# Attention value product moved to four column tiles of the tensor array, with a transpose back before normalisation

A Trainium2 kernel in raw Bass, reviewed for correctness before it was run.

## The reference

~~~python
import numpy as np
import jax
import jax.numpy as jnp
def _softmax(x, axis=-1):
    return jax.nn.softmax(x, axis=axis)
def _gelu(x):
    return jax.nn.gelu(x, approximate=True)
def _silu(x):
    return jax.nn.silu(x)
def _sigmoid(x):
    return jax.nn.sigmoid(x)
def _layernorm(x, axis=-1, eps=1e-05):
    m = jnp.mean(x, axis=axis, keepdims=True)
    v = jnp.var(x, axis=axis, keepdims=True)
    return (x - m) / jnp.sqrt(v + eps)
def _scatter_add(tgt, idx, src, axis=0):
    return tgt.at[idx].add(src)
def _segment_sum(src, seg, n):
    return jax.ops.segment_sum(src, seg, n)
kernel_name = 'mk_xattn_ffn_d2_seqx_r4_6aefb0'
def setup_inputs(seed: int=0):
    np.random.seed(seed)
    _w = jnp.asarray
    def _rec_inputs():
        import jax
        import jax.numpy as jnp
        _rk = jax.random.key(seed)
        x = -0.0002928 + 1 * jax.random.normal(jax.random.fold_in(_rk, 1), (8, 112, 256), jnp.float32)
        _lenS = 112 - jax.random.randint(jax.random.fold_in(_rk, 7), (8,), 0, max(1, 112 // 4) + 1, jnp.int32)
        _lenS2 = 375 - jax.random.randint(jax.random.fold_in(_rk, 8), (8,), 0, max(1, 375 // 4) + 1, jnp.int32)
        _ctx_1024P = jax.random.normal(jax.random.fold_in(_rk, 11), (8, 16, 256), jnp.float32)
        _ctx_1024c = jax.random.dirichlet(jax.random.fold_in(_rk, 511), 0.3 * jnp.ones((16,), jnp.float32), (8, 375))
        _ctx_1024t = jnp.einsum('bsk,bkd->bsd', _ctx_1024c, _ctx_1024P)
        _ctx_1024t = _ctx_1024t * jax.lax.rsqrt(jnp.mean(jnp.square(_ctx_1024t)) + 1e-12) * 0.953939
        ctx_1024 = -1.39393e-06 + 0.999914 * (_ctx_1024t + 0.3 * jax.random.normal(jax.random.fold_in(_rk, 611), (8, 375, 256), jnp.float32))
        _validS = jnp.arange(112)[None, :] < _lenS[:, None]
        _validS2 = jnp.arange(375)[None, :] < _lenS2[:, None]
        _causal = jnp.tril(jnp.ones((112, 112), dtype=bool))
        mask_SxS2_fk0 = jnp.where(jnp.broadcast_to(_validS2[0:1, :], (112, 375)), -1000000000.0, 0.0).astype(jnp.float32)
        return (x, ctx_1024, mask_SxS2_fk0)
    x, ctx_1024, mask_SxS2_fk0 = _rec_inputs()
    def _L0_xattn_setup():
        import jax, jax.numpy as jnp
        import numpy as np
        EMBED_DIM = 256
        NUM_HEADS = 16
        HEAD_DIM = EMBED_DIM // NUM_HEADS
        SCALE = HEAD_DIM ** (-0.5)
        key = jax.random.key(seed)
        ks = jax.random.split(key, 8)
        B, Nq, Nkv, C = (2, 512, 512, EMBED_DIM)
        s = C ** (-0.5)
        return {'q': jax.random.normal(ks[0], (B, Nq, C), dtype=jnp.float32), 'kv': jax.random.normal(ks[1], (B, Nkv, C), dtype=jnp.float32), 'w_q': jax.random.normal(ks[2], (C, C), dtype=jnp.float32) * s, 'b_q': jnp.zeros((C,), dtype=jnp.float32), 'w_kv': jax.random.normal(ks[3], (C, 2 * C), dtype=jnp.float32) * s, 'b_kv': jnp.zeros((2 * C,), dtype=jnp.float32), 'w_out': jax.random.normal(ks[4], (C, C), dtype=jnp.float32) * s, 'b_out': jnp.zeros((C,), dtype=jnp.float32)}
    _L0_xattn_all = _L0_xattn_setup()
    _L0_xattn_in = {k: v for k, v in _L0_xattn_all.items() if k in ('w_q', 'b_q', 'w_kv', 'b_kv', 'w_out', 'b_out')}
    del _L0_xattn_all
    def _L0_ffn_setup():
        import jax, jax.numpy as jnp
        import numpy as np
        import math
        MAX_NORM = 0.95
        CURVATURE = 1.0
        TOP_K = 2
        EPS = 1e-07
        def _project_to_ball(x):
            norm = jnp.clip(jnp.linalg.norm(x, axis=-1, keepdims=True), EPS, None)
            scale = jnp.where(norm > MAX_NORM, MAX_NORM / norm, jnp.ones_like(norm))
            return x * scale
        key = jax.random.key(seed)
        ks = jax.random.split(key, 8)
        B, N, D, E, F = (2, 512, 256, 8, 1024)
        x = jax.random.normal(ks[0], (B, N, D), dtype=jnp.float32)
        c = jax.random.normal(ks[1], (E, D), dtype=jnp.float32)
        centroids = c / jnp.linalg.norm(c, axis=-1, keepdims=True) * 0.5
        Wp = jax.random.normal(ks[2], (D, D), dtype=jnp.float32) * 0.02
        bp = jnp.zeros((D,), dtype=jnp.float32)
        W1 = jax.random.normal(ks[3], (E, D, F), dtype=jnp.float32) * 0.02
        b1 = jnp.zeros((E, F), dtype=jnp.float32)
        W2 = jax.random.normal(ks[4], (E, F, D), dtype=jnp.float32) * 0.02
        b2 = jnp.zeros((E, D), dtype=jnp.float32)
        return {'x': x, 'centroids': centroids, 'Wp': Wp, 'bp': bp, 'W1': W1, 'b1': b1, 'W2': W2, 'b2': b2}
    _L0_ffn_all = _L0_ffn_setup()
    _L0_ffn_in = {k: v for k, v in _L0_ffn_all.items() if k in ('centroids', 'Wp', 'bp', 'W1', 'b1', 'W2', 'b2')}
    del _L0_ffn_all
    def _L1_xattn_setup():
        import jax, jax.numpy as jnp
        import numpy as np
        B, S, D, H = (2, 512, 256, 16)
        A = D // H
        NEG = -1000000000.0
        key = jax.random.key(seed)
        ks = jax.random.split(key, 5)
        std = 1.0 / np.sqrt(D)
        query = jax.random.normal(ks[0], (B, S, D), dtype=jnp.float32)
        context = jax.random.normal(ks[1], (B, S, D), dtype=jnp.float32)
        Wq = jax.random.normal(ks[2], (D, D), dtype=jnp.float32) * std
        Wkv = jax.random.normal(ks[3], (2 * D, D), dtype=jnp.float32) * std
        Wout = jax.random.normal(ks[4], (D, D), dtype=jnp.float32) * std
        mask = jnp.where(jnp.tril(jnp.ones((S, S), dtype=bool)), 0.0, NEG).astype(jnp.float32)
        return {'query': query, 'context': context, 'Wq': Wq, 'Wkv': Wkv, 'Wout': Wout, 'mask': mask}
    _L1_xattn_all = _L1_xattn_setup()
    _L1_xattn_in = {k: v for k, v in _L1_xattn_all.items() if k in ('Wq', 'Wkv', 'Wout')}
    del _L1_xattn_all
    def _L1_ffn_setup():
        import jax, jax.numpy as jnp
        import numpy as np
        B, S, D_MODEL, D_HIDDEN = (4, 512, 256, 1024)
        def act_quant(x):
            scale = 127.0 / jnp.clip(jnp.max(jnp.abs(x), axis=-1, keepdims=True), 1e-05)
            return jnp.clip(jnp.round(x * scale), -128, 127) / scale
        def weight_quant(w):
            scale = 1.0 / jnp.clip(jnp.mean(jnp.abs(w)), 1e-05)
            return jnp.clip(jnp.round(w * scale), -1, 1) / scale
        def bit_linear(x, w):
            xq = x + jax.lax.stop_gradient(act_quant(x) - x)
            wq = w + jax.lax.stop_gradient(weight_quant(w) - w)
            return jnp.einsum('bsd,hd->bsh', xq, wq)
        def depthwise_conv1d(x_bcl, w, b):
            y = jax.lax.conv_general_dilated(x_bcl, w, window_strides=(1,), padding=[(1, 1)], dimension_numbers=('NCH', 'OIH', 'NCH'), feature_group_count=x_bcl.shape[1])
            return y + b[None, :, None]
        key = jax.random.key(seed)
        ks = jax.random.split(key, 5)
        lim1 = 1.0 / np.sqrt(D_MODEL)
        lim2 = 1.0 / np.sqrt(D_HIDDEN)
        limc = 1.0 / np.sqrt(3.0)
        return {'x': jax.random.normal(ks[0], (B, S, D_MODEL), dtype=jnp.float32), 'w1': jax.random.uniform(ks[1], (D_HIDDEN, D_MODEL), jnp.float32, -lim1, lim1), 'conv_w': jax.random.uniform(ks[2], (D_HIDDEN, 1, 3), jnp.float32, -limc, limc), 'conv_b': jax.random.uniform(ks[3], (D_HIDDEN,), jnp.float32, -limc, limc), 'w2': jax.random.uniform(ks[4], (D_MODEL, D_HIDDEN), jnp.float32, -lim2, lim2)}
    _L1_ffn_all = _L1_ffn_setup()
    _L1_ffn_in = {k: v for k, v in _L1_ffn_all.items() if k in ('w1', 'conv_w', 'conv_b', 'w2')}
    del _L1_ffn_all
    return {'x': x, 'ctx_1024': ctx_1024, 'mask_SxS2_fk0': mask_SxS2_fk0, 'L0_xattn_w_q': _L0_xattn_in['w_q'], 'L0_xattn_b_q': _L0_xattn_in['b_q'], 'L0_xattn_w_kv': _L0_xattn_in['w_kv'], 'L0_xattn_b_kv': _L0_xattn_in['b_kv'], 'L0_xattn_w_out': _L0_xattn_in['w_out'], 'L0_xattn_b_out': _L0_xattn_in['b_out'], 'L0_ffn_centroids': _L0_ffn_in['centroids'], 'L0_ffn_Wp': _L0_ffn_in['Wp'], 'L0_ffn_bp': _L0_ffn_in['bp'], 'L0_ffn_W1': _L0_ffn_in['W1'], 'L0_ffn_b1': _L0_ffn_in['b1'], 'L0_ffn_W2': _L0_ffn_in['W2'], 'L0_ffn_b2': _L0_ffn_in['b2'], 'L1_xattn_Wq': _L1_xattn_in['Wq'], 'L1_xattn_Wkv': _L1_xattn_in['Wkv'], 'L1_xattn_Wout': _L1_xattn_in['Wout'], 'L1_ffn_w1': _L1_ffn_in['w1'], 'L1_ffn_conv_w': _L1_ffn_in['conv_w'], 'L1_ffn_conv_b': _L1_ffn_in['conv_b'], 'L1_ffn_w2': _L1_ffn_in['w2']}
def reference(x, ctx_1024, mask_SxS2_fk0, L0_xattn_w_q, L0_xattn_b_q, L0_xattn_w_kv, L0_xattn_b_kv, L0_xattn_w_out, L0_xattn_b_out, L0_ffn_centroids, L0_ffn_Wp, L0_ffn_bp, L0_ffn_W1, L0_ffn_b1, L0_ffn_W2, L0_ffn_b2, L1_xattn_Wq, L1_xattn_Wkv, L1_xattn_Wout, L1_ffn_w1, L1_ffn_conv_w, L1_ffn_conv_b, L1_ffn_w2):
    import jax
    import jax.numpy as jnp
    def _L0_xattn_ref(q, kv, w_q, b_q, w_kv, b_kv, w_out, b_out):
        import jax, jax.numpy as jnp
        import numpy as np
        EMBED_DIM = 256
        NUM_HEADS = 16
        HEAD_DIM = EMBED_DIM // NUM_HEADS
        SCALE = HEAD_DIM ** (-0.5)
        B, Nq, C = q.shape
        _, Nkv, _ = kv.shape
        H, D = (NUM_HEADS, HEAD_DIM)
        qp = (q @ w_q + b_q).reshape(B, Nq, H, D).transpose(0, 2, 1, 3)
        kvp = (kv @ w_kv + b_kv).reshape(B, Nkv, 2, H, D).transpose(2, 0, 3, 1, 4)
        kp, vp = (kvp[0], kvp[1])
        attn = jnp.einsum('bhqd,bhkd->bhqk', qp, kp) * SCALE
        attn = jax.nn.softmax(attn, axis=-1)
        out = jnp.einsum('bhqk,bhkd->bhqd', attn, vp)
        out = out.transpose(0, 2, 1, 3).reshape(B, Nq, C)
        return out @ w_out + b_out
    def _L0_ffn_ref(x, centroids, Wp, bp, W1, b1, W2, b2):
        import jax, jax.numpy as jnp
        import numpy as np
        import math
        MAX_NORM = 0.95
        CURVATURE = 1.0
        TOP_K = 2
        EPS = 1e-07
        def _project_to_ball(x):
            norm = jnp.clip(jnp.linalg.norm(x, axis=-1, keepdims=True), EPS, None)
            scale = jnp.where(norm > MAX_NORM, MAX_NORM / norm, jnp.ones_like(norm))
            return x * scale
        B, N, D = x.shape
        E = centroids.shape[0]
        x_hyper = _project_to_ball(x @ Wp + bp)
        c_proj = _project_to_ball(centroids)
        x_norm_sq = jnp.sum(x_hyper * x_hyper, axis=-1)
        c_norm_sq = jnp.sum(c_proj * c_proj, axis=-1)
        x_norm_sq = jnp.clip(x_norm_sq, None, 0.99)
        c_norm_sq = jnp.clip(c_norm_sq, None, 0.99)
        dot = jnp.einsum('bnd,ed->bne', x_hyper, c_proj)
        diff_sq = jnp.maximum(x_norm_sq[..., None] + c_norm_sq - 2.0 * dot, 0.0)
        denom = (1.0 - x_norm_sq)[..., None] * (1.0 - c_norm_sq) + EPS
        arg = jnp.clip(1.0 + 2.0 * diff_sq / denom, 1.0 + EPS, None)
        dist = jnp.arccosh(arg)
        routing_logits = -dist / math.sqrt(CURVATURE)
        top_v, top_i = jax.lax.top_k(routing_logits, TOP_K)
        top_w = jax.nn.softmax(top_v, axis=-1)
        comb = jnp.sum(jax.nn.one_hot(top_i, E, dtype=x.dtype) * top_w[..., None], axis=2)
        h = jax.nn.gelu(jnp.einsum('bnd,edf->bnef', x, W1) + b1, approximate=False)
        y = jnp.einsum('bnef,efd->bned', h, W2) + b2
        out = jnp.einsum('bne,bned->bnd', comb, y)
        return out
    def _L1_xattn_ref(query, context, Wq, Wkv, Wout, mask):
        import jax, jax.numpy as jnp
        import numpy as np
        B, S, D, H = (2, 512, 256, 16)
        A = D // H
        NEG = -1000000000.0
        b, q_len, d = query.shape
        c_len = context.shape[1]
        h, a = (H, A)
        scale = 1.0 / np.sqrt(d)
        q = query @ Wq.T
        kv = context @ Wkv.T
        k, v = jnp.split(kv, 2, axis=-1)
        q = q.reshape(b, q_len, h, a)
        k = k.reshape(b, c_len, h, a)
        v = v.reshape(b, c_len, h, a)
        scores = jnp.einsum('bqha,bkha->bqkh', q, k)
        scores = scores + mask[None, :, :, None]
        attn = jax.nn.softmax(scores * scale, axis=2)
        out = jnp.einsum('bqkh,bkha->bqha', attn, v).reshape(b, q_len, d)
        return out @ Wout.T
    def _L1_ffn_ref(x, w1, conv_w, conv_b, w2):
        import jax, jax.numpy as jnp
        import numpy as np
        B, S, D_MODEL, D_HIDDEN = (4, 512, 256, 1024)
        def act_quant(x):
            scale = 127.0 / jnp.clip(jnp.max(jnp.abs(x), axis=-1, keepdims=True), 1e-05)
            return jnp.clip(jnp.round(x * scale), -128, 127) / scale
        def weight_quant(w):
            scale = 1.0 / jnp.clip(jnp.mean(jnp.abs(w)), 1e-05)
            return jnp.clip(jnp.round(w * scale), -1, 1) / scale
        def bit_linear(x, w):
            xq = x + jax.lax.stop_gradient(act_quant(x) - x)
            wq = w + jax.lax.stop_gradient(weight_quant(w) - w)
            return jnp.einsum('bsd,hd->bsh', xq, wq)
        def depthwise_conv1d(x_bcl, w, b):
            y = jax.lax.conv_general_dilated(x_bcl, w, window_strides=(1,), padding=[(1, 1)], dimension_numbers=('NCH', 'OIH', 'NCH'), feature_group_count=x_bcl.shape[1])
            return y + b[None, :, None]
        h = bit_linear(x, w1)
        h = depthwise_conv1d(h.transpose(0, 2, 1), conv_w, conv_b)
        h = h.transpose(0, 2, 1)
        h = jax.nn.silu(h)
        return bit_linear(h, w2)
    x = x + _L0_xattn_ref(_layernorm(x, axis=-1), ctx_1024, L0_xattn_w_q, L0_xattn_b_q, L0_xattn_w_kv, L0_xattn_b_kv, L0_xattn_w_out, L0_xattn_b_out)
    x = x + _L0_ffn_ref(_layernorm(x, axis=-1), L0_ffn_centroids, L0_ffn_Wp, L0_ffn_bp, L0_ffn_W1, L0_ffn_b1, L0_ffn_W2, L0_ffn_b2)
    x = x + _L1_xattn_ref(_layernorm(x, axis=-1), ctx_1024, L1_xattn_Wq, L1_xattn_Wkv, L1_xattn_Wout, mask_SxS2_fk0)
    x = x + _L1_ffn_ref(_layernorm(x, axis=-1), L1_ffn_w1, L1_ffn_conv_w, L1_ffn_conv_b, L1_ffn_w2)
    return x
_drawn_inputs = setup_inputs
def setup_inputs(seed=0):
    import zlib
    import numpy as np
    out = dict(_drawn_inputs(seed))
    spreads = {'L0_xattn_b_q': (0.0, 0.387),
     'L0_xattn_b_kv': (0.0, 0.1),
     'L0_xattn_b_out': (0.0, 0.1),
     'L0_ffn_bp': (0.0, 0.1),
     'L0_ffn_b1': (0.0, 0.404),
     'L0_ffn_b2': (0.0, 0.1)}
    factors = {}
    for name, (base, spread) in spreads.items():
        noise = np.random.default_rng([zlib.crc32(name.encode()), seed]).standard_normal(out[name].shape)
        drawn = base * np.exp(spread * noise) if base else spread * noise
        out[name] = jnp.asarray(drawn.astype(out[name].dtype))
    for name, factor in factors.items():
        out[name] = (out[name] * factor).astype(out[name].dtype)
    return out
~~~

## The kernel before

This version passed the check below.

Parts that the change does not touch are left out, as marked.

~~~python
import concourse.bass as bass
from concourse import mybir
from contextlib import ExitStack
F32 = mybir.dt.float32
F32R = mybir.dt.float32r
BF16 = mybir.dt.bfloat16
ALU = mybir.AluOpType
ACT = mybir.ActivationFunctionType
AX = mybir.AxisListType
B, S, D = 8, 112, 256
H, DH = 16, 16
SK = 375
SKP = SK + 1
KC, KP = 3, 125
T = B * S
DC = D // 128
HALF = T // 2
HP = H // 2
NS = 3 * DH
NSM = NS + 2
E, F = 8, 1024
FC = F // 128
LN_EPS = 1e-5
AV0, E0, O0, X0, Y0, R0 = 2, 2, 1, 1, 1, 2
GROUPS = 4
def head_of(group, n):
    return 4 * (group // 2) + n, group % 2
class Batch:
# ... lines 29 to 46 left out
def xattn_ffn_kernel(nc, x, ctx, mask, w_q0, b_q0, w_kv0, b_kv0, w_out0, b_out0, centroids, w_p, b_p,
# ... lines 48 to 50 left out
    def sb(name, shape, dt=F32):
        return scope[-1].enter_context(nc.sbuf_tensor(name, shape, dt))
    def pb(name, shape=(128, 512), dt=F32):
        return scope[-1].enter_context(nc.psum_tensor(name, list(shape), dt))
    phase_sems = []
    def sem(name):
        phase_sems.append(nc.alloc_semaphore(name))
# ... lines 58 to 63 left out
    q_dram = nc.dram_tensor("q_parts", (2, D, B, S), F32)
    k_dram = [nc.dram_tensor(f"k_parts{j}", (2, D, SKP), F32) for j in range(2)]
    with main:
# ... lines 67 to 74 left out
        with setup:
# ... lines 76 to 79 left out
            with nc.Block() as block:
# ... lines 81 to 85 left out
                def _(pool):
                    nc.gpsimd.memset(ident[:], 0.0).then_inc(id_zero, 1)
                    nc.gpsimd.memset(ones[:], 1.0).then_inc(id_zero, 1)
                    pool.wait_ge(id_zero, 1)
# ... lines 90 to 92 left out
                def _(dve):
                    dve.wait_ge(id_done, 1)
                    for n in range(4):
                        nc.vector.tensor_copy(ident_r[:, n * S:(n + 1) * S], ident[:, 0:S]).then_inc(idr_done, 1)
        end_phase()
        def layer_norm(tag, squares):
# ... lines 99 to 109 left out
            def dve_steps(dve, link):
                link(nc.vector.tensor_reduce(sums[:], x_sb[:], AX.X, ALU.add))
                link(nc.vector.tensor_scalar(sums[:], sums[:], 1.0 / D, None, ALU.mult))
                nc.vector.tensor_tensor(xn[:], x_sb[:], wide(sums), ALU.subtract).then_inc(centred, 1)
                dve.wait_ge(squared, 1)
                link(nc.vector.tensor_reduce(var[:], squares, AX.X, ALU.add))
# ... lines 116 to 126 left out
        def chain(name):
            s = sem(name)
            n = [0]
            def bind(eng):
                def link(ins):
                    n[0] += 1
                    ins.then_inc(s, 1)
                    eng.wait_ge(s, n[0])
                return link
            return bind
        def queries(tag, loads, transposed, bias_q):
            st = ExitStack()
            scope.append(st)
            with st:
# ... lines 141 to 163 left out
                with nc.Block() as block:
# ... lines 165 to 176 left out
                    def _(act):
                        ln_act(act)
                        if transposed:
                            for n in range(8):
                                act.wait_ge(wt_ps, n + 1)
                                nc.scalar.activation(w_attn[:, n // 2, n % 2, :], banks[n % 4][:, 0:D],
                                                     ACT.Copy).then_inc(wt_out, 1)
                        for n in range(4):
                            c, half = n // 2, n % 2
                            act.wait_ge(t_ps, n + 1)
                            nc.scalar.activation(xnt[:, 0, c, half * HALF:(half + 1) * HALF],
                                                 banks[n][:, 0:HALF], ACT.Copy).then_inc(t_hi, 1)
                        if bias_q is not None:
                            act.wait_ge(bias_in, 16)
                        for n in range(4):
# ... lines 192 to 197 left out
                            else:
                                nc.scalar.activation(dst, banks[n][:, 0:HALF], ACT.Copy).then_inc(q_f, 1)
                    @block.gpsimd
                    def _(pool):
                        if transposed:
                            pool.wait_ge(wt_out, 8)
                        else:
                            pool.wait_ge(w_in, 16 * n_loads)
                        nc.gpsimd.tensor_copy(wr_attn[:, 0], w_attn[:]).then_inc(w_hi, 1)
# ... lines 207 to 229 left out
                    def _(pe):
                        if transposed:
                            pe.wait_ge(w_in, 16 * n_loads)
                            for n in range(8):
# ... lines 234 to 236 left out
                                for o in range(DC):
                                    last = nc.tensor.transpose(banks[n % 4][:, o * 128:(o + 1) * 128],
                                                               nat[:, which, o, c * 128:(c + 1) * 128], ident[:])
                                last.then_inc(wt_ps, 1)
                            pe.wait_ge(wt_out, 8)
                        pe.wait_ge(xn_ready, 1)
                        for n in range(4):
                            c, half = n // 2, n % 2
                            for b in range(4):
                                last = nc.tensor.transpose(banks[n][:, b * S:(b + 1) * S],
                                                           xn[:, 4 * half + b, c * 128:(c + 1) * 128],
                                                           ident[0:S, 0:S])
                            last.then_inc(t_ps, 1)
                        pe.wait_ge(w_lo, 1)
                        pe.wait_ge(t_lo, 4)
                        for n in range(4):
                            m, half = n // 2, n % 2
                            cols = slice(half * HALF, (half + 1) * HALF)
                            ms = slice(m * 128, (m + 1) * 128)
                            product3(nc, banks[n][:, 0:HALF],
                                     [(wr_attn[:, 0, 0, k, ms], wr_attn[:, 1, 0, k, ms]) for k in range(DC)],
                                     [(xnt[:, 0, k, cols], xnt[:, 1, k, cols]) for k in range(DC)]).then_inc(q_ps, 1)
            end_phase()
        def attention(tag, scale, bias_kv, bias_out, mask):
            st = ExitStack()
            scope.append(st)
            with st:
                ctx_sb = sb(f"{tag}_ctx", [KP, 2, KC, D])
                ct = sb(f"{tag}_ct", [128, 2, DC, SKP], F32R)
                kf = sb(f"{tag}_kf", [128, DC, SKP])
                kp = sb(f"{tag}_kp", [128, 2, DC, SKP], F32R)
                kst = sb(f"{tag}_kst", [128, 2, HP, SKP], F32R)
                qst = sb(f"{tag}_qst", [128, 2, HP, S], F32R)
                q2 = sb(f"{tag}_q2", [128, HP, S], F32R)
                vx = sb(f"{tag}_v", [KP, 2, KC, H, DH + 1])
                mx = sb(f"{tag}_mx", [S, HP, 2])
                mparts = sb(f"{tag}_mparts", [S, HP, 2, 64], F32R)
                es = sb(f"{tag}_e", [KP, 2, KC, 4 * S])
                rsum = sb(f"{tag}_rsum", [S, H])
                o_sb = sb(f"{tag}_o", [S, H, DH])
                ot = sb(f"{tag}_ot", [128, 2, DC, S], F32R)
                bk = sb(f"{tag}_bk", [128, DC])
                bv = sb(f"{tag}_bv", [KP, D])
                bo = sb(f"{tag}_bo", [1, D])
                mask_sb = sb(f"{tag}_mask", [S, SK])
                mask_r = sb(f"{tag}_mask_r", [S, 2, SK], F32R)
                masked = sb(f"{tag}_masked", [S, 2, SK])
                prep = [pb(f"{tag}_prep{i}") for i in range(2)]
                s1 = [pb(f"{tag}_s1_{i}") for i in range(2)]
                s2 = [pb(f"{tag}_s2_{i}") for i in range(2)]
                av = pb(f"{tag}_av")
                small = pb(f"{tag}_small")
                const_in = sem(f"{tag}_const_in")
                filled = sem(f"{tag}_filled")
                mask_parts = sem(f"{tag}_mask_parts")
                ctx_in = [sem(f"{tag}_ctx_in{j}") for j in range(2)]
                kst_in = [sem(f"{tag}_kst_in{j}") for j in range(2)]
                qst_in = [sem(f"{tag}_qst_in{j}") for j in range(2)]
                k_stored = sem(f"{tag}_k_stored")
                ct_ps = sem(f"{tag}_ct_ps")
                ct_hi = sem(f"{tag}_ct_hi")
                ct_lo = sem(f"{tag}_ct_lo")
                k_ps = sem(f"{tag}_k_ps")
                k_f = sem(f"{tag}_k_f")
                k_hi = sem(f"{tag}_k_hi")
                k_lo = sem(f"{tag}_k_lo")
                v_ps = sem(f"{tag}_v_ps")
                v_out = sem(f"{tag}_v_out")
                s1_ps = sem(f"{tag}_s1_ps")
                max_out = sem(f"{tag}_max_out")
                max_hi = sem(f"{tag}_max_hi")
                max_lo = sem(f"{tag}_max_lo")
                m_ps = sem(f"{tag}_m_ps")
                s2_ps = sem(f"{tag}_s2_ps")
                e_out = sem(f"{tag}_e_out")
                av_ps = sem(f"{tag}_av_ps")
                rsum_out = sem(f"{tag}_rsum_out")
                o_out = sem(f"{tag}_o_out")
                ot_ps = sem(f"{tag}_ot_ps")
                ot_hi = sem(f"{tag}_ot_hi")
                y_ps = sem(f"{tag}_y_ps")
                q2_out = sem(f"{tag}_q2_out")
                ot_lo = sem(f"{tag}_ot_lo")
                x_added = sem(f"{tag}_x_added")
                tick = sb(f"{tag}_tick", [1, 8])
                n_const = 48 if bias_kv is not None else 16
                n_fill = 4 + 4 + 3
                def half_view(tile, j, hi):
                    return tile[64 * hi:64 * hi + 64, j]
                with nc.Block() as block:
                    @block.sync
                    def _(sp):
                        if mask is not None:
                            sp.dma_start(mask_sb[:], mask).then_inc(const_in, 16)
                        else:
                            sp.dma_start(bk[:], bias_kv[0:D].rearrange("(c p) -> p c", p=128), allow_slow_non_contiguous=True).then_inc(const_in, 16)
                            sp.dma_start(bv[:], bias_kv[D:2 * D].rearrange("(o n) -> o n", o=1)
                                         .broadcast_to([KP, D])).then_inc(const_in, 16)
                            sp.dma_start(bo[:], bias_out.rearrange("(o n) -> o n", o=1)).then_inc(const_in, 16)
                        def load_ctx(b, at):
                            src = ctx[bass.ds(at, 1)].rearrange("o (c p) d -> p (o c) d", p=KP)
                            sp.dma_start(ctx_sb[:, b.parity], src).then_inc(ctx_in[b.parity], 16)
                        def load_q(b, at):
                            for hi in range(2):
                                for slot, part in enumerate((0, 0, 1)):
                                    src = q_dram[part][:, bass.ds(at, 1), :]
                                    src = src.rearrange("(t e d) o q -> e d (t o) q", e=2, d=DH)[hi]
                                    row = 64 * hi + DH * slot
                                    sp.dma_start(qst[row:row + DH, b.parity].bitcast(F32), src)\
                                        .then_inc(qst_in[b.parity], 16)
                        def store_k(b, parts_done):
# ... lines 348 to 351 left out
                        def load_k(b, stored):
                            sp.wait_ge(k_stored, stored)
                            for hi in range(2):
                                for slot, part in enumerate((0, 1, 0)):
                                    src = k_dram[b.parity][part].rearrange("(t e d) n -> e d t n", e=2, d=DH)[hi]
                                    row = 64 * hi + DH * slot
                                    sp.dma_start(kst[row:row + DH, b.parity].bitcast(F32), src)\
                                        .then_inc(kst_in[b.parity], 16)
                        sp.wait_ge(filled, n_fill)
# ... lines 361 to 371 left out
                        with sp.Fori(0, B // 2 - 1) as pair:
                            for parity in range(2):
# ... lines 374 to 380 left out
                                parts_ahead = held(ahead.count(DC, DC))
                                s2_b = held(b.count(GROUPS * KC, GROUPS * KC))
                                stored_ahead = held(ahead.count(32, 32))
                                sp.wait_ge(ct_ps, transposed_b)
                                load_ctx(ahead, batch)
                                sp.wait_ge(q2_out, q2_b)
                                sp.wait_ge(s1_ps, s1_b)
                                load_q(ahead, batch)
                                sp.wait_ge(kst_in[parity], kst_b)
                                store_k(ahead, parts_ahead)
                                sp.wait_ge(s2_ps, s2_b)
                                load_k(ahead, stored_ahead)
                    @block.scalar
                    def _(act):
                        def exps(b, g):
                            for kc in range(KC):
                                act.wait_ge(s2_ps, b.count(GROUPS * KC, g * KC + kc + 1))
                                if kc == 0:
                                    act.wait_ge(av_ps, b.count(GROUPS, AV0 + g - 1))
                                nc.scalar.activation(es[:, g % 2, kc, :], s2[(g * KC + kc) % 2][0:KP, 0:4 * S],
                                                     ACT.Exp, scale=scale).then_inc(e_out, 1)
                        def output(b):
                            act.wait_ge(ot_ps, b.count(1, 1))
                            nc.scalar.activation(ot[:, 0].rearrange("p c q -> p (c q)"), small[:, 0:DC * S],
                                                 ACT.Copy).then_inc(ot_hi, 1)
                        def prepare(b, first):
                            for c in range(DC):
                                act.wait_ge(ct_ps, b.count(DC, c + 1))
                                nc.scalar.activation(ct[:, 0, c, 0:SK], prep[c][:, 0:SK], ACT.Copy).then_inc(ct_hi, 1)
                            for m in range(DC):
                                act.wait_ge(k_ps, b.count(DC, m + 1))
                                if not first:
                                    act.wait_ge(k_lo, b.count(DC, 0))
                                if bias_kv is not None:
                                    nc.scalar.activation(kf[:, m], prep[m][:, 0:SKP], ACT.Identity,
                                                         bias=bk[:, m:m + 1]).then_inc(k_f, 1)
                                else:
                                    nc.scalar.activation(kf[:, m], prep[m][:, 0:SKP], ACT.Copy).then_inc(k_f, 1)
                        act.wait_ge(filled, n_fill)
                        act.wait_ge(const_in, n_const)
                        for n in range(E0):
                            nc.scalar.activation(tick[:, 4 + n:5 + n], ones[0:1, 0:1], ACT.Exp).then_inc(e_out, 1)
                        prepare(Batch(0, 0), True)
                        prepare(Batch(0, 1), False)
                        def turn(b, ahead):
                            for g in range(GROUPS):
                                exps(b, g)
                            output(b)
# ... lines 429 to 436 left out
                    def _(dve):
                        def maxima(b, g):
                            for n in range(4):
                                t, hi = head_of(g, n)
                                i = 4 * g + n
                                dve.wait_ge(s1_ps, b.count(H, i + 1))
                                if mask is not None:
                                    nc.vector.memset(tick[:, i % 2:i % 2 + 1], 0.0)
                                    nc.vector.tensor_tensor_reduce(
                                        out=masked[:, i % 2], in0=s1[i % 2][0:S, 0:SK], in1=mask_sb[:], scale=1.0,
                                        scalar=-3.0e38, op0=ALU.add, op1=ALU.max,
                                        accum_out=mx[:, t, hi:hi + 1]).then_inc(max_out, 1)
                                else:
                                    nc.vector.reduce_max(mx[:, t, hi:hi + 1], s1[i % 2][0:S, 0:SK], AX.X)\
                                        .then_inc(max_out, 1)
                        def shift(b):
                            dve.wait_ge(max_out, b.count(H, H))
                            nc.vector.tensor_copy(mparts[:, :, :, NS], mx[:]).then_inc(max_hi, 1)
                            dve.wait_ge(max_hi, b.count(1, 1))
                            nc.vector.tensor_tensor(mparts[:, :, :, NS + 1], mx[:], mparts[:, :, :, NS].bitcast(F32),
                                                    ALU.subtract).then_inc(max_lo, 1)
                            dve.wait_ge(qst_in[b.parity], b.own(96))
                            for n in range(2):
                                dve.wait_ge(m_ps, b.count(2, n + 1))
                                nc.vector.tensor_tensor(
                                    q2[:, 4 * n:4 * n + 4, :], qst[:, b.parity, 4 * n:4 * n + 4, :].bitcast(F32),
                                    small[:, 0:4 * S].rearrange("p (t q) -> p t q", t=4),
                                    ALU.subtract).then_inc(q2_out, 1)
                        def output(b):
                            dve.wait_ge(av_ps, b.count(GROUPS, AV0 + GROUPS))
                            sums = av[0:S, 0:H * (DH + 1)].rearrange("p (h d) -> p h d", h=H)
                            nc.vector.reciprocal(rsum[:], sums[:, :, DH]).then_inc(rsum_out, 1)
                            dve.wait_ge(rsum_out, b.count(1, 1))
                            nc.vector.tensor_tensor(o_sb[:], sums[:, :, 0:DH],
                                                    rsum[:].rearrange("p (h o) -> p h o", o=1)
                                                    .broadcast_to([S, H, DH]), ALU.mult).then_inc(o_out, 1)
                            dve.wait_ge(ot_hi, b.count(1, 1))
                            nc.vector.tensor_tensor(ot[:, 1].rearrange("p c q -> p (c q)"), small[:, 0:DC * S],
                                                    ot[:, 0].rearrange("p c q -> p (c q)").bitcast(F32),
                                                    ALU.subtract).then_inc(ot_lo, 1)
                            dve.wait_ge(y_ps, b.count(1, 1))
                            row = x_sb[:, bass.ds(b.index(), 1), :].rearrange("p o d -> p (o d)")
                            nc.vector.tensor_tensor(row, row, small[0:S, 0:D], ALU.add).then_inc(x_added, 1)
                        def prepare(b, first):
                            for c in range(DC):
                                dve.wait_ge(ct_hi, b.count(DC, c + 1))
                                nc.vector.tensor_tensor(ct[:, 1, c, 0:SK], prep[c][:, 0:SK],
                                                        ct[:, 0, c, 0:SK].bitcast(F32), ALU.subtract).then_inc(ct_lo, 1)
                            for m in range(DC):
                                dve.wait_ge(k_f, b.count(DC, m + 1))
                                if not first:
                                    dve.wait_ge(k_stored, b.count(32, 0))
                                nc.vector.tensor_copy(kp[:, 0, m], kf[:, m]).then_inc(k_hi, 1)
                                dve.wait_ge(k_hi, b.count(DC, m + 1))
                                nc.vector.tensor_tensor(kp[:, 1, m], kf[:, m], kp[:, 0, m].bitcast(F32),
                                                        ALU.subtract).then_inc(k_lo, 1)
                            for kc in range(KC):
                                dve.wait_ge(v_ps, b.count(KC, kc + 1))
                                dst = vx[:, b.parity, kc, :, 0:DH]
                                src = prep[kc % 2][0:KP, 0:D].rearrange("p (h d) -> p h d", h=H)
                                if bias_kv is not None:
                                    nc.vector.tensor_tensor(dst, src, bv[:].rearrange("p (h d) -> p h d", h=H),
                                                            ALU.add).then_inc(v_out, 1)
                                else:
                                    nc.vector.tensor_copy(dst, src).then_inc(v_out, 1)
                        for j in range(2):
                            for row in (32, 96):
                                nc.vector.memset(kst[row:row + 32, j].bitcast(F32), 1.0).then_inc(filled, 1)
                                nc.vector.memset(qst[row:row + 32, j].bitcast(F32), 0.0).then_inc(filled, 1)
                        nc.vector.memset(vx[:], 1.0).then_inc(filled, 1)
                        nc.vector.memset(mparts[:].bitcast(F32), 0.0).then_inc(filled, 1)
                        nc.vector.memset(ct[:].bitcast(F32), 0.0).then_inc(filled, 1)
                        dve.wait_ge(filled, n_fill)
                        dve.wait_ge(const_in, n_const)
                        nc.vector.memset(tick[:, 2:3], 0.0).then_inc(o_out, 1)
                        nc.vector.memset(tick[:, 3:4], 0.0).then_inc(x_added, 1)
                        if mask is not None:
                            nc.vector.tensor_copy(mask_r[:, 0], mask_sb[:]).then_inc(mask_parts, 1)
# ... lines 515 to 518 left out
                        prepare(Batch(0, 1), False)
                        for g in range(GROUPS):
                            maxima(Batch(0, 0), g)
                        shift(Batch(0, 0))
                        def turn(b, ahead):
                            if ahead >= 1:
                                for g in range(GROUPS):
                                    maxima(b.plus(1), g)
                                shift(b.plus(1))
# ... lines 528 to 536 left out
                    def _(pe):
                        def first_batch(b):
                            return isinstance(b.pair, int) and b.pair == 0 and b.parity == 0
                        def prepare(b):
                            pe.wait_ge(ctx_in[b.parity], b.own(16))
                            for c in range(DC):
                                if not first_batch(b):
                                    pe.wait_ge(v_out, b.count(KC, -c))
                                for kc in range(KC):
                                    last = nc.tensor.transpose(prep[c][:, kc * KP:(kc + 1) * KP],
                                                               ctx_sb[:, b.parity, kc, c * 128:(c + 1) * 128],
                                                               ident[0:KP, 0:KP])
                                last.then_inc(ct_ps, 1)
                            pe.wait_ge(ct_lo, b.count(DC, DC))
                            for m in range(DC):
                                ms = slice(m * 128, (m + 1) * 128)
                                product3(nc, prep[m][:, 0:SKP],
                                         [(wr_attn[:, 0, 1, k, ms], wr_attn[:, 1, 1, k, ms]) for k in range(DC)],
                                         [(ct[:, 0, k], ct[:, 1, k]) for k in range(DC)]).then_inc(k_ps, 1)
                            for kc in range(KC):
                                if kc < 2:
                                    pe.wait_ge(k_f, b.count(DC, kc + 1))
                                else:
                                    pe.wait_ge(v_out, b.count(KC, 1))
                                ks = slice(kc * KP, (kc + 1) * KP)
                                product3(nc, prep[kc % 2][0:KP, 0:D],
                                         [(ct[:, 0, k, ks], ct[:, 1, k, ks]) for k in range(DC)],
                                         [(wr_attn[:, 0, 2, k], wr_attn[:, 1, 2, k]) for k in range(DC)])\
                                    .then_inc(v_ps, 1)
                        def scores_for_max(b, g):
                            for n in range(4):
                                t, hi = head_of(g, n)
                                i = 4 * g + n
                                if i == 0:
                                    pe.wait_ge(kst_in[b.parity], b.own(96))
                                    pe.wait_ge(qst_in[b.parity], b.own(96))
                                if i >= 2 or not first_batch(b):
                                    pe.wait_ge(max_out, b.count(H, i - 1))
                                rows = slice(64 * hi, 64 * hi + NS)
                                nc.tensor.matmul(s1[i % 2][0:S, 0:SKP], qst[rows, b.parity, t], kst[rows, b.parity, t],
                                                 start=True, stop=True).then_inc(s1_ps, 1)
                        def max_rows(b):
                            pe.wait_ge(max_lo, b.count(1, 1))
                            for n in range(2):
                                if n:
                                    pe.wait_ge(q2_out, b.count(2, 1))
                                elif not first_batch(b):
                                    pe.wait_ge(x_added, b.count(1, X0 - 1))
                                for i in range(4):
                                    last = nc.tensor.matmul(small[:, i * S:(i + 1) * S],
                                                            mparts[:, 4 * n + i].rearrange("p e r -> p (e r)"),
                                                            ident_r[0:S, 0:S], start=True, stop=True)
                                last.then_inc(m_ps, 1)
                        def scores(b, g):
                            if g == 0:
                                pe.wait_ge(q2_out, b.count(2, 2))
                            for kc in range(KC):
                                i = g * KC + kc
                                pe.wait_ge(e_out, b.count(GROUPS * KC, E0 + i - 1))
                                ks = slice(kc * KP, (kc + 1) * KP)
                                bank = s2[i % 2]
                                if mask is not None:
                                    for part in range(2):
                                        nc.tensor.matmul(bank[0:KP, 0:4 * S], mask_r[:, part, ks], ident_r[0:S, :],
                                                         start=part == 0, stop=False)
                                for n in range(4):
                                    t, hi = head_of(g, n)
                                    rows = slice(64 * hi, 64 * hi + NSM)
                                    last = nc.tensor.matmul(bank[0:KP, n * S:(n + 1) * S], kst[rows, b.parity, t, ks],
                                                            q2[rows, t], start=mask is None, stop=mask is None or n == 3)
                                last.then_inc(s2_ps, 1)
                        def values(b, g):
                            if g == 0:
                                pe.wait_ge(o_out, b.count(1, O0))
                            pe.wait_ge(e_out, b.count(GROUPS * KC, E0 + (g + 1) * KC))
                            for n in range(4):
                                t, hi = head_of(g, n)
                                h = 2 * t + hi
                                for kc in range(KC):
                                    last = nc.tensor.matmul(av[0:S, h * (DH + 1):(h + 1) * (DH + 1)],
                                                            es[:, g % 2, kc, n * S:(n + 1) * S],
                                                            vx[:, b.parity, kc, h], start=kc == 0, stop=kc == KC - 1)
                            last.then_inc(av_ps, 1)
                        def output(b, ahead):
                            pe.wait_ge(o_out, b.count(1, O0 + 1))
                            if ahead:
                                pe.wait_ge(q2_out, b.plus(1).count(2, 2))
                            for c in range(DC):
                                last = nc.tensor.transpose(small[:, c * S:(c + 1) * S],
                                                           o_sb[:, c * 8:(c + 1) * 8, :].rearrange("p h d -> p (h d)"),
                                                           ident[0:S, 0:S])
                            last.then_inc(ot_ps, 1)
                            pe.wait_ge(ot_lo, b.count(1, 1))
                            if bias_out is not None:
                                nc.tensor.matmul(small[0:S, 0:D], ones[0:1, 0:S], bo[:], start=True, stop=False)
                            product3(nc, small[0:S, 0:D],
                                     [(ot[:, 0, k], ot[:, 1, k]) for k in range(DC)],
                                     [(wr_attn[:, 0, 3, k], wr_attn[:, 1, 3, k]) for k in range(DC)],
                                     first=bias_out is None).then_inc(y_ps, 1)
                        pe.wait_ge(filled, n_fill)
                        pe.wait_ge(const_in, n_const)
                        if mask is not None:
                            pe.wait_ge(mask_parts, 2)
                        for _ in range(AV0):
                            nc.tensor.matmul(av[0:2, 0:2], ident[:, 0:2], ident[:, 0:2], start=True, stop=True)\
                                .then_inc(av_ps, 1)
                        prepare(Batch(0, 0))
                        prepare(Batch(0, 1))
                        for g in range(GROUPS):
                            scores_for_max(Batch(0, 0), g)
                        max_rows(Batch(0, 0))
                        def turn(b, ahead):
                            for g in range(GROUPS):
                                scores(b, g)
                                if g:
                                    values(b, g - 1)
                                if ahead >= 1:
                                    scores_for_max(b.plus(1), g)
                            values(b, GROUPS - 1)
                            if ahead >= 1:
                                max_rows(b.plus(1))
# ... lines 658 to 666 left out
        def experts_phase():
            st = ExitStack()
            scope.append(st)
            with st:
# ... lines 671 to 737 left out
                W = 2048
# ... lines 739 to 756 left out
                with nc.Block() as block:
# ... lines 758 to 795 left out
                    def _(act):
                        def upper(e, which):
                            parts = (w1p, w2p)[which][:, e.parity].rearrange("p t a b -> p t (a b)")
                            act.wait_ge(w_in[which], e.count(16, 16))
                            nc.scalar.activation(parts[:, 0], stage[:, which], ACT.Copy).then_inc(w_hi[which], 1)
                        act.wait_ge(small_in, 80)
                        nc.scalar.activation(cen_sq[:], cen[:], ACT.Square, accum_out=cen_s[:, 0:1]).then_inc(cen_ss, 1)
# ... lines 803 to 807 left out
                        for n in range(4):
                            c, half = n // 2, n % 2
                            act.wait_ge(t_ps, n + 1)
                            nc.scalar.activation(xnt[:, 0, c, half * HALF:(half + 1) * HALF],
                                                 ((hb + yb)[n])[:, 0:HALF], ACT.Copy).then_inc(t_hi, 1)
                        for n in range(4):
                            m, half = n // 2, n % 2
# ... lines 815 to 1042 left out
        def bit_ffn_phase():
            st = ExitStack()
            scope.append(st)
            with st:
                NR = 2.0 ** 23 * 1.5
# ... lines 1048 to 1107 left out
                with nc.Block() as block:
# ... lines 1109 to 1116 left out
                    def _(act):
                        ln_act(act)
                        for n in range(4):
                            act.wait_ge(wt_ps, n + 1)
                            dst = wu_t[:, n] if n < 2 else wd_t[:, 4 * (n - 2):4 * (n - 1)].rearrange("p c d -> p (c d)")
                            nc.scalar.activation(dst, pt[n % 2][:], ACT.Copy).then_inc(wt_out, 1)
                        for n in range(2):
                            act.wait_ge(row_ps, 2 * n + 2)
                            for half in range(2):
                                nc.scalar.activation((row1, row2)[n][:, half * HALF:(half + 1) * HALF],
                                                     pr[half][:, 0:HALF], ACT.Copy).then_inc(row_out, 1)
                            if n:
                                break
# ... lines 1130 to 1227 left out
                    def _(pe):
# ... lines 1229 to 1231 left out
                        for n in range(4):
                            pe.wait_ge(wq_out, 1 if n < 2 else 2)
                            if n >= 2:
                                pe.wait_ge(wt_out, n - 1)
# ... lines 1236 to 1318 left out
_INS = ["x", "ctx_1024", "mask_SxS2_fk0", "L0_xattn_w_q", "L0_xattn_b_q", "L0_xattn_w_kv", "L0_xattn_b_kv",
# ... lines 1320 to 1322 left out
def kernel(**inputs):
# ... lines 1324 to 1329 left out
    for name in _INS:
        a = _np.ascontiguousarray(inputs[name])
        arrays[f"in_{name}"] = a
        args.append(nc.dram_tensor(f"in_{name}", a.shape, _mybir.dt.from_np(a.dtype), kind="ExternalInput").ap())
    args.append(nc.dram_tensor("out_x", (B, S, D), _mybir.dt.float32, kind="ExternalOutput").ap())
# ... lines 1335 to 1338 left out
~~~

## The change

The value product of each attention group used to run four heads one after another, with the exponentials as stationary operand and only 17 output columns each. The new version makes the values stationary, padded to 32 columns per head with ones. Each of the four heads of a group then goes to its own 32-column tile and its own 32 partitions of `av`, so that the four can run side by side. ScalarE copies the bank to `avs`, TensorE transposes it into `small`, and VectorE divides by the row sums found in the ones columns, giving the same `o_sb` as before.

~~~diff
--- before.py
+++ after.py
@@ -267,13 +267,14 @@
                 kp = sb(f"{tag}_kp", [128, 2, DC, SKP], F32R)
                 kst = sb(f"{tag}_kst", [128, 2, HP, SKP], F32R)
                 qst = sb(f"{tag}_qst", [128, 2, HP, S], F32R)
                 q2 = sb(f"{tag}_q2", [128, HP, S], F32R)
-                vx = sb(f"{tag}_v", [KP, 2, KC, H, DH + 1])
+                vx = sb(f"{tag}_v", [KP, 2, KC, H, 32])
                 mx = sb(f"{tag}_mx", [S, HP, 2])
                 mparts = sb(f"{tag}_mparts", [S, HP, 2, 64], F32R)
                 es = sb(f"{tag}_e", [KP, 2, KC, 4 * S])
                 rsum = sb(f"{tag}_rsum", [S, H])
+                avs = sb(f"{tag}_avs", [128, GROUPS * S])
                 o_sb = sb(f"{tag}_o", [S, H, DH])
                 ot = sb(f"{tag}_ot", [128, 2, DC, S], F32R)
                 bk = sb(f"{tag}_bk", [128, DC])
                 bv = sb(f"{tag}_bv", [KP, D])
@@ -309,8 +310,10 @@
                 m_ps = sem(f"{tag}_m_ps")
                 s2_ps = sem(f"{tag}_s2_ps")
                 e_out = sem(f"{tag}_e_out")
                 av_ps = sem(f"{tag}_av_ps")
+                avs_out = sem(f"{tag}_avs_out")
+                avt_ps = sem(f"{tag}_avt_ps")
                 rsum_out = sem(f"{tag}_rsum_out")
                 o_out = sem(f"{tag}_o_out")
                 ot_ps = sem(f"{tag}_ot_ps")
                 ot_hi = sem(f"{tag}_ot_hi")
@@ -399,8 +402,10 @@
                                     act.wait_ge(av_ps, b.count(GROUPS, AV0 + g - 1))
                                 nc.scalar.activation(es[:, g % 2, kc, :], s2[(g * KC + kc) % 2][0:KP, 0:4 * S],
                                                      ACT.Exp, scale=scale).then_inc(e_out, 1)
                         def output(b):
+                            act.wait_ge(av_ps, b.count(GROUPS, AV0 + GROUPS))
+                            nc.scalar.activation(avs[:], av[:, 0:GROUPS * S], ACT.Copy).then_inc(avs_out, 1)
                             act.wait_ge(ot_ps, b.count(1, 1))
                             nc.scalar.activation(ot[:, 0].rearrange("p c q -> p (c q)"), small[:, 0:DC * S],
                                                  ACT.Copy).then_inc(ot_hi, 1)
                         def prepare(b, first):
@@ -462,15 +467,19 @@
                                     q2[:, 4 * n:4 * n + 4, :], qst[:, b.parity, 4 * n:4 * n + 4, :].bitcast(F32),
                                     small[:, 0:4 * S].rearrange("p (t q) -> p t q", t=4),
                                     ALU.subtract).then_inc(q2_out, 1)
                         def output(b):
-                            dve.wait_ge(av_ps, b.count(GROUPS, AV0 + GROUPS))
-                            sums = av[0:S, 0:H * (DH + 1)].rearrange("p (h d) -> p h d", h=H)
-                            nc.vector.reciprocal(rsum[:], sums[:, :, DH]).then_inc(rsum_out, 1)
+                            dve.wait_ge(avt_ps, b.count(1, 1))
+                            heads = small[0:S, :].rearrange("p (h r) -> p h r", r=32)
+                            nc.vector.reciprocal(rsum[:], heads[:, :, DH]).then_inc(rsum_out, 1)
                             dve.wait_ge(rsum_out, b.count(1, 1))
-                            nc.vector.tensor_tensor(o_sb[:], sums[:, :, 0:DH],
-                                                    rsum[:].rearrange("p (h o) -> p h o", o=1)
-                                                    .broadcast_to([S, H, DH]), ALU.mult).then_inc(o_out, 1)
+                            by_half = o_sb[:].rearrange("p (a n e) d -> p a e n d", n=4, e=2)
+                            for g in range(GROUPS):
+                                ins = nc.vector.tensor_tensor(
+                                    by_half[:, g // 2, g % 2], heads[:, 4 * g:4 * g + 4, 0:DH],
+                                    rsum[:, 4 * g:4 * g + 4].rearrange("p (h o) -> p h o", o=1)
+                                    .broadcast_to([S, 4, DH]), ALU.mult)
+                            ins.then_inc(o_out, 1)
                             dve.wait_ge(ot_hi, b.count(1, 1))
                             nc.vector.tensor_tensor(ot[:, 1].rearrange("p c q -> p (c q)"), small[:, 0:DC * S],
                                                     ot[:, 0].rearrange("p c q -> p (c q)").bitcast(F32),
                                                     ALU.subtract).then_inc(ot_lo, 1)
@@ -608,20 +617,27 @@
                         def values(b, g):
                             if g == 0:
                                 pe.wait_ge(o_out, b.count(1, O0))
                             pe.wait_ge(e_out, b.count(GROUPS * KC, E0 + (g + 1) * KC))
-                            for n in range(4):
-                                t, hi = head_of(g, n)
-                                h = 2 * t + hi
-                                for kc in range(KC):
-                                    last = nc.tensor.matmul(av[0:S, h * (DH + 1):(h + 1) * (DH + 1)],
-                                                            es[:, g % 2, kc, n * S:(n + 1) * S],
-                                                            vx[:, b.parity, kc, h], start=kc == 0, stop=kc == KC - 1)
+                            for kc in range(KC):
+                                for n in range(4):
+                                    t, hi = head_of(g, n)
+                                    last = nc.tensor.matmul(av[32 * n:32 * n + 32, g * S:(g + 1) * S],
+                                                            vx[:, b.parity, kc, 2 * t + hi],
+                                                            es[:, g % 2, kc, n * S:(n + 1) * S], start=kc == 0,
+                                                            stop=kc == KC - 1, tile_position=(0, 32 * n))
                             last.then_inc(av_ps, 1)
                         def output(b, ahead):
-                            pe.wait_ge(o_out, b.count(1, O0 + 1))
                             if ahead:
                                 pe.wait_ge(q2_out, b.plus(1).count(2, 2))
+                            else:
+                                pe.wait_ge(x_added, b.count(1, X0))
+                            pe.wait_ge(avs_out, b.count(1, 1))
+                            for g in range(GROUPS):
+                                last = nc.tensor.transpose(small[0:S, g * 128:(g + 1) * 128],
+                                                           avs[:, g * S:(g + 1) * S], ident[:])
+                            last.then_inc(avt_ps, 1)
+                            pe.wait_ge(o_out, b.count(1, O0 + 1))
                             for c in range(DC):
                                 last = nc.tensor.transpose(small[:, c * S:(c + 1) * S],
                                                            o_sb[:, c * 8:(c + 1) * 8, :].rearrange("p h d -> p (h d)"),
                                                            ident[0:S, 0:S])
~~~

## The check

The check is the build for the chip, then a run in the instruction-level simulator with its race detector on. The run must end, and the outputs must be finite and agree with the reference within bounds. The ways it can end:

A. it passes
B. a data race: two accesses to the same memory (SBUF, PSUM or DRAM) that nothing orders, a PSUM bank conflict among them
C. a semaphore race: a wait that different increments can meet, or an increment or clear that is not ordered with a wait and can change what the wait sees
D. deadlock or hang: instructions wait on each other for ever, whether the build finds the cycle, the simulator stops, or the run times out
E. NaN or inf turns up in an output or on the way
F. wrong values: finite, but they differ from the reference by more than the check allows
G. a read of memory that was never written or still holds another tile's data, or an access out of bounds
H. the build refuses the kernel: no space, an operand or instruction that the hardware rules do not allow, or a check of the builder such as low-precision accumulation
I. the chip stops the program with an error

## The review, before the run

**Layout.** Stationary `vx[:, b.parity, kc, 2 * t + hi]` is [125, 32] and moving `es[:, g % 2, kc, n * S:(n + 1) * S]` is [125, 112]. The output is [32, 112] at `av[32 * n:32 * n + 32, g * S:(g + 1) * S]`.
- Four groups use 448 of the bank's 512 columns, and n = 0..3 covers all 128 partitions. The ScalarE read of `av[:, 0:GROUPS * S]` therefore meets only written data.
- `nc.vector.memset(vx[:], 1.0)` covers the widened tile and `prepare` overwrites only `0:DH`. Rows 16..31 of each quadrant hold the row sum.

**Head order.** After the transpose, column 128g + 32n + r is row r of head (g, n), so `heads` and `rsum` are indexed by 4g + n. `head_of` gives h = 8(g//2) + 2n + g%2. The view `"p (a n e) d -> p a e n d"` has h = 8a + 2n + e, so a = g//2 and e = g%2. This matches.

**Accumulation flags.** With `kc` outermost, four groups are open at once in one bank. The Trainium skill's "PSUM — Partial Sum Buffer" says that a first matmul clears bits over the bank times the quadrants it writes, and that groups in different quadrants are independent. Each head owns one quadrant. A later g clears bits of finished columns but leaves their data.

**Bank `av`.**
- ScalarE reads after `av_ps` reaches 4i + 6, which is two seeds plus every group through batch i.
- PE waits on `avs_out` in `output(b)`, before `values(b+1, 0)` in its own stream.

**Tile `avs`.** It is a single buffer. The next ScalarE write follows its wait on `ot_ps(b)`. That comes after `o_out(b)`, which comes after `avt_ps(b)`, so the transposes have finished reading.

**Bank `small`.**
- With a batch ahead, PE waits for `q2_out` of b+1 to reach its second count, so both `max_rows` halves have been read. `max_rows` itself waited for `x_added` of b-1.
- For the last batch the new branch waits `x_added` ≥ 7 + 1 = 8, which is one seed plus batches 0..6.
- VectorE reads after `avt_ps`. PE overwrites only after `o_out` ≥ i + 2, which is the seed plus batches 0..i.

**One increment for four VectorE operations.** Only the last multiply carries `o_out`, so the first three rely on in-order completion. The passing kernel already relies on it. DVE waits `ct_hi` at c + 1 while ScalarE issues both copies without ordering them by that semaphore, and Pool waits `id_zero` at 1 with two memsets incrementing. Their reads of `rsum` are ordered by the `rsum_out` wait.

**Deadlock.** On PE, `max_rows(b+1)` precedes `output(b)`, and on VectorE `shift(b+1)` precedes it. ScalarE reaches its copy after `exps(b, 3)`, needing only `values(b, 3)`. The old handshake through `ot_ps`, `ot_hi` and `ot_lo` already forced the three engines to agree on where `output` stands relative to `prepare`. The new waits sit inside that same step.

**Semaphore counts.** `avs_out` and `avt_ps` get one increment per batch and are waited for at i + 1. Each has one producer engine, and both are made with `sem`, which adds them to `phase_sems`.

**Space.** `vx` grows from 6528 to 12288 bytes per partition and `avs` adds 1792. The attention tiles total about 97 KB. PSUM still uses eight banks.

**Operand rules.** Transpose input [128, 112] with `ident[:]` gives [112, 128], and the last slice ends at column 512. Each multiply has one PSUM input. `es` and `vx` are plain F32, not F32R, which forces all column groups.

**Numerics.** The same fp32 products and sums are formed, with an extra transpose through the identity. The row sums stay positive.

**Least trusted place.** `tile_position=(0, 32 * n)` on an fp32 matmul, including column 96, interleaved with the other open groups. The builder must accept it, and the simulator must keep the bits by quadrant. The position matches the operands' start partitions, as the skill's "TensorE: Matmul & The Clock Gate" requires.

Chances: A 0.83, B 0.04, C 0.01, D 0.02, E 0.01, F 0.03, G 0.01, H 0.04, I 0.01.

Forecast: A

## The result

The version passed the check.

## Which parts matter

Each of these was run through the same check:

- the change without its part at lines 466 to 472 (from `dve.wait_ge(av_ps, b.count(GROUPS, AV0 + GROUPS))`) of the kernel before: failed with a data race ("PsumBankConflict: PSUM bank conflict (core 0): DVE READ(a0_av) and the earlier Activation READ(a0_av) both use PSUM bank 6, partitions 0-31, and nothing orders them: the earlier instruction is Activation instruction #33 and engine DVE is only synchronized with Activation instructions through #32. Two engines may not access one 2048-byte PSUM bank within the same 32-partition quadrant at the same time, reads included and whether or not their bytes overlap (here partitions 0-127 on Activation and 0-111 on DVE): the bank is one single-ported RAM per partiti")
- the change without its part at lines 612 to 624 (from `for n in range(4):`) of the kernel before: was refused by the build ("AssertionError: matmul output free dimension mismatch: expected 32 (rhs free dimension), but got 17 /   line 545, in attention: @block.tensor /   line 672, in _: turn(Batch(pair, parity), 2)")

## Why

The whole change ran and passed. The two runs with a part left out bear on two places, and the rest is read from the code.

**Readers of `av`.** ScalarE now reads the bank with `nc.scalar.activation(avs[:], av[:, 0:GROUPS * S], ACT.Copy)`, and VectorE no longer reads it. With the old VectorE part kept, both engines start after the same `av_ps` count and nothing orders them. That run failed with a bank conflict, "DVE READ(a0_av) and the earlier Activation READ(a0_av)". Two reads are enough for it. In the full change VectorE waits on `avt_ps` and reads `small`.

**Reuse of `av`.** PE passes `pe.wait_ge(avs_out, b.count(1, 1))` in `output(b)` before it reaches `values` of the next batch. The kept wait on `o_out` is no independent guard, because `o_out` follows `avt_ps`, which follows `avs_out` only through this same wait on PE.

**Reuse of `small`.** The old `output` first waited on `o_out` of its own batch. VectorE issues that multiply after the residual add of the previous batch. The new transposes run before `o_out`, so that cover is gone.
- With a batch ahead, `max_rows` has waited for the earlier `x_added`, and `q2_out` of the next batch shows both halves read.
- For the last batch, index 7, the new `pe.wait_ge(x_added, b.count(1, X0))` asks for 8: one seed and batches 0 to 6. Without it, PE could write `small` while VectorE still adds batch 6 from it (not run).
- The second set of transposes into `small` stays behind `o_out`.

**Reuse of `avs`.** One buffer is enough. ScalarE waits for `ot_ps` in the same `output` before its next copy, and PE issues the `avs` transposes before those that raise `ot_ps`.

**Open accumulation groups.** `kc` is now outermost, so four heads accumulate at once in one bank. Each has its own 32 partitions, `av[32 * n:32 * n + 32, ...]`, so a `start` in one quadrant leaves the others' bits alone. With the old layout, heads side by side on the same partitions, the same loop order would let one head's `start` clear another's bits and lose its first partial sum (not run).

**Shapes.** The width of `vx` and the output slice in `values` must agree. With the old `values` loop and the widened `vx`, the build refused: "expected 32 (rhs free dimension), but got 17". That run says nothing about `tile_position`.

**Padding and order.** `nc.vector.memset(vx[:], 1.0)` fills the columns from `DH` on, so all 128 partitions of `av` are written and row `DH` of each quadrant is the row sum. A fill of only 17 columns would have left unwritten operands (not run). The transposed order 4g + n is undone by `"p (a n e) d -> p a e n d"`, with h = 8(g // 2) + 2n + g % 2, as `head_of` gives.

**One increment for four multiplies.** Only the last raises `o_out`. The race detector accepted this, so in the check PE's wait on the last multiply's increment covers the three multiplies before it on VectorE.

**Not settled.** No run leaves out the `avs_out` wait, the `x_added` branch or `tile_position` on its own. Nothing shown measures speed or the size of the remaining error.

## On a chip

The simulator pass leaves open whether fp32 column tiles, the one at column 96 included, behave on silicon as simulated, and whether the four really overlap. The Trainium skill's "TensorE: Matmul & The Clock Gate" reports column-tiled and 4×4-tiled runs with matmuls completing in program order, but does not state their dtype. No chip run of this kernel is shown.

## The review in hindsight

The forecast was right. Two steps, both read from the code and not tested by a run of their own, bear most on it. One was "Each head owns one quadrant", which closes the risk of four open groups in one bank. The other was the count for the last batch, "≥ 7 + 1 = 8, which is one seed plus batches 0..6", which closes the reuse of `small` in the last batch after the wait on `o_out` moved down.

There is one real gap. Under "Bank `av`" the review orders ScalarE's read against PE's writes, but does not say that VectorE must no longer read the bank. The run with the old VectorE part kept shows that a second reader on another engine, with nothing to order it, is itself a conflict. The removed line `sums = av[0:S, 0:H * (DH + 1)]...` beside the added ScalarE copy, both behind the same `av_ps` count, showed this in the diff.

The doubt about `tile_position` was fairly placed: the build accepted it and the values agreed.

## What to carry to other kernels

When a PSUM result gains a reader on another engine, check that every old reader of that bank has moved away or is ordered with the new one; two unordered reads were enough to fail here. When a wait moves later in a stream, list what it covered for the instructions that now run before it, the last trip included. When accumulation groups are interleaved in one bank, check whether any two share a 32-partition quadrant, where one's `start` clears the other's bits. When an operand is padded to a new width, check the output shape of every matmul that takes its full width.
